# A change to a kernel

A Trainium2 kernel in Tile for eight cores. Each change is traced through the code before it is run; then its result is given, and at the end why.

## The inputs

From the reference program:

~~~python
kernel_name = 'mk_adj_resnorm_d2_adj_256_a046ff'
def setup_float32(seed: int = 0):
    np.random.seed(seed)
    _w = jnp.asarray
    def _rec_inputs():
        import jax
        import jax.numpy as jnp
        _gk = jax.random.key(0)
        x = -0.0003929 + 0.9999 * jax.random.normal(jax.random.fold_in(_gk, 1), (16, 1024, 256), jnp.float32)
        _w = (1.0 + jnp.arange(1024, dtype=jnp.float32)) ** -0.5
        _w = _w / _w.mean()
        _pij = jnp.clip(0.03125 * _w[:, None] * _w[None, :], 0.0, 1.0)
        _a = jax.random.uniform(jax.random.fold_in(_gk, 2), (1024, 1024)) < _pij
        _a = jnp.logical_or(_a, jnp.swapaxes(_a, -1, -2))
        _a = jnp.logical_or(_a, jnp.eye(1024, dtype=bool))
        _af = _a.astype(jnp.float32)
        _af = _af * jax.random.uniform(jax.random.fold_in(_gk, 3), (1024, 1024), jnp.float32, 0.05, 1)
        adj = _af
        return x, adj
    x, adj = _rec_inputs()
    def _L0_gnn_setup():
        import jax, jax.numpy as jnp
        import numpy as np
        EPS = 1e-05
        def _batchnorm(x, gamma, beta):
            mu = jnp.mean(x, axis=0)
            var = jnp.var(x, axis=0)
            return (x - mu) * jax.lax.rsqrt(var + EPS) * gamma + beta
        key = jax.random.key(0)
        ks = jax.random.split(key, 4)
        b, n, d, h, o = (32, 2048, 256, 512, 256)
        features = jax.random.normal(ks[0], (b, n, d), dtype=jnp.float32)
        A = jax.random.uniform(ks[1], (n, n), dtype=jnp.float32)
        lim1 = float(np.sqrt(6.0 / (d + h)))
        W1 = jax.random.uniform(ks[2], (h, d), minval=-lim1, maxval=lim1, dtype=jnp.float32)
        b1 = jnp.zeros((h,), jnp.float32)
        lim2 = float(np.sqrt(6.0 / (h + o)))
        W2 = jax.random.uniform(ks[3], (o, h), minval=-lim2, maxval=lim2, dtype=jnp.float32)
        b2 = jnp.zeros((o,), jnp.float32)
        g1 = jnp.ones((h,), jnp.float32)
        be1 = jnp.zeros((h,), jnp.float32)
        g2 = jnp.ones((o,), jnp.float32)
        be2 = jnp.zeros((o,), jnp.float32)
        return {'features': features, 'A': A, 'W1': W1, 'b1': b1, 'g1': g1, 'be1': be1, 'W2': W2, 'b2': b2, 'g2': g2, 'be2': be2}
    _L0_gnn_all = _L0_gnn_setup()
    _L0_gnn_in = {k: v for k, v in _L0_gnn_all.items() if k in ('W1', 'b1', 'g1', 'be1', 'W2', 'b2', 'g2', 'be2', )}
    del _L0_gnn_all
    def _L1_gnn_setup():
        import jax, jax.numpy as jnp
        import numpy as np
        HEADS = 4
        key = jax.random.key(0)
        k1, k2, k3 = jax.random.split(key, 3)
        B, N, C = (16, 1024, 256)
        x = jax.random.normal(k1, (B, N, C), dtype=jnp.float32)
        para = jnp.ones((1, C, 32, 32), dtype=jnp.float32)
        adj = jax.random.normal(k2, (N, N), dtype=jnp.float32)
        kv_w = jax.random.normal(k3, (C, 2 * C), dtype=jnp.float32) * 0.02
        return {'x': x, 'para': para, 'adj': adj, 'kv_w': kv_w}
    _L1_gnn_all = _L1_gnn_setup()
    _L1_gnn_in = {k: v for k, v in _L1_gnn_all.items() if k in ('para', 'kv_w', )}
    del _L1_gnn_all
    return {
        "x": x,
        "adj": adj,
        "L0_gnn_W1": _L0_gnn_in["W1"],
        "L0_gnn_b1": _L0_gnn_in["b1"],
        "L0_gnn_g1": _L0_gnn_in["g1"],
        "L0_gnn_be1": _L0_gnn_in["be1"],
        "L0_gnn_W2": _L0_gnn_in["W2"],
        "L0_gnn_b2": _L0_gnn_in["b2"],
        "L0_gnn_g2": _L0_gnn_in["g2"],
        "L0_gnn_be2": _L0_gnn_in["be2"],
        "L1_gnn_para": _L1_gnn_in["para"],
        "L1_gnn_kv_w": _L1_gnn_in["kv_w"],
    }
def setup_inputs():
    return {k: jnp.asarray(v).astype(jnp.bfloat16) for k, v in setup_float32(0).items()}
~~~

## The kernel

This version passes the check below.

~~~python
import numpy as np
import concourse.bass as bass
from concourse import mybir
from concourse.replica_groups import PhysicalAddress, get_dma_mask_from_physical, logical_to_physical_core_id
from concourse.dve_ops import TENSOR_MUL_SAT
BF = mybir.dt.bfloat16
F32 = mybir.dt.float32
ALU = mybir.AluOpType
ACTF = mybir.ActivationFunctionType
NB = 2
N = 1024
C = 256
H = 512
HEADS = 4
EPS = 1e-5
SCALE = (1.0 + 1e-6) / (8.0 + 1e-6)
GROUPS = [list(range(8))]
def input_shard_spec():
    return {"x": (("core_a", "core_b", "hbm"), None, None)}
def kernel(tc, ins, outs):
    nc = tc.nc
    x_d, adj_d = ins["x"], ins["adj"]
    w1_d, w2_d = ins["L0_gnn_W1"], ins["L0_gnn_W2"]
    g1_d, be1_d = ins["L0_gnn_g1"], ins["L0_gnn_be1"]
    g2_d, be2_d = ins["L0_gnn_g2"], ins["L0_gnn_be2"]
    para_d, kvw_d = ins["L1_gnn_para"], ins["L1_gnn_kv_w"]
    out_d = outs[0]
    PE = mybir.EngineType.PE
    is0 = nc.sync.partition_id() == 0
    from contextlib import ExitStack
    with ExitStack() as st:
        sb = st.enter_context(tc.sbuf_pool(name="sb", bufs=1))
        ptp = st.enter_context(tc.sbuf_pool(name="ptp", bufs=8))
        small = st.enter_context(tc.sbuf_pool(name="small", bufs=4))
        nc.scalar.preload_act_table_set("natural_log_exp_and_others")
        ident = sb.tile([128, 128], BF, name="ident")
        nc.gpsimd.memset(ident[:], 0.0)
        nc.gpsimd.affine_select(
            out=ident[:], in_=ident[:], compare_op=ALU.not_equal, fill=1.0,
            base=0, pattern=[[-1, 128]], channel_multiplier=1,
        )
        ones = sb.tile([128, 128], BF, name="ones")
        nc.vector.memset(ones[:], 1.0)
        neg1 = sb.tile([128, 1], BF, name="neg1")
        nc.vector.memset(neg1[:], -1.0)
        epst = sb.tile([128, 1], F32, name="epst")
        nc.vector.memset(epst[:], EPS)
        onef = sb.tile([128, 1], F32, name="onef")
        nc.vector.memset(onef[:], 1.0)
        rsum = sb.tile([128, 8], F32, name="rsum")
        nc.vector.memset(rsum[:], 0.0)
        warmt = sb.tile([128, 512], BF, name="warmt")
        nc.vector.memset(warmt[:], 0.0)
        adj = sb.tile([128, 8, N], BF, name="adj")
        adj_v = adj_d[:, :].rearrange("(j p) m -> p j m", p=128)
        for j in range(8):
            nc.sync.dma_start(out=adj[:, j, :], in_=adj_v[:, j, :])
        x = sb.tile([128, NB, 8, C], BF, name="x")
        for b in range(NB):
            nc.sync.dma_start(out=x[:, b], in_=x_d[b, :, :].rearrange("(j p) c -> p j c", p=128))
        w1 = sb.tile([128, 4, C], BF, name="w1")
        nc.sync.dma_start(out=w1[:], in_=w1_d[:, :].rearrange("(j p) c -> p j c", p=128))
        w2 = sb.tile([128, 2, H], BF, name="w2")
        nc.sync.dma_start(out=w2[:], in_=w2_d[:, :].rearrange("(j p) c -> p j c", p=128))
        gbr = sb.tile([12, 128], BF, name="gbr")
        nc.sync.dma_start(out=gbr[0:4, :], in_=g1_d[:].rearrange("(j p) -> j p", p=128))
        nc.sync.dma_start(out=gbr[4:8, :], in_=be1_d[:].rearrange("(j p) -> j p", p=128))
        nc.sync.dma_start(out=gbr[8:10, :], in_=g2_d[:].rearrange("(j p) -> j p", p=128))
        nc.sync.dma_start(out=gbr[10:12, :], in_=be2_d[:].rearrange("(j p) -> j p", p=128))
        kvw = sb.tile([128, 2, H], BF, name="kvw")
        nc.sync.dma_start(out=kvw[:], in_=kvw_d[:, :].rearrange("(j p) c -> p j c", p=128))
        para = sb.tile([128, 2, N], BF, name="para")
        nc.sync.dma_start(
            out=para[:],
            in_=para_d[:, :, :, :].rearrange("o (j p) a b -> p (o j) (a b)", p=128),
        )
        every = sb.tile([128, 8, NB, 8, C], BF, name="every")
        st1 = sb.tile([128, 4, 3], F32, name="st1")
        st1a = sb.tile([128, 8, 4, 3], F32, name="st1a")
        st2 = sb.tile([128, 2, 3], F32, name="st2")
        st2a = sb.tile([128, 8, 2, 3], F32, name="st2a")
        nc.gpsimd.memset(st1[:], 1.0)
        nc.gpsimd.memset(st2[:], 1.0)
        cc = st.enter_context(tc.collective(
            replica_groups=GROUPS, shared_outs=[st1a[:], st2a[:], every[:]], sems=11,
        ))
        bns1 = sb.tile([128, 4, NB * 2, 6], F32, name="bns1")
        bns2 = sb.tile([128, 2, NB * 2, 6], F32, name="bns2")
        z = sb.tile([128, NB, 2, N], BF, name="z")
        h2 = [sb.tile([128, 4, N], BF, name=f"h2{b}", tag=f"h2{b}") for b in range(2)]
        gb = sb.tile([128, 12], F32, name="gb")
        def bn_coef(sta, nj, g_ap, be_ap, tag):
            mv = sb.tile([128, nj, 2], F32, name="mv" + tag)
            for j in range(nj):
                nc.vector.bn_aggr(out=mv[:, j, :], in_=sta[:, :, j, :])
            rs = sb.tile([128, nj], F32, name="rs" + tag)
            nc.scalar.activation(out=rs[:], in_=mv[:, :, 1], func=ACTF.Ln, bias=epst[:])
            nc.scalar.activation(out=rs[:], in_=rs[:], func=ACTF.Exp, scale=-0.5)
            s = sb.tile([128, nj], F32, name="s" + tag)
            nc.vector.tensor_mul(out=s[:], in0=rs[:], in1=g_ap)
            t = sb.tile([128, nj], F32, name="t" + tag)
            nc.vector.tensor_mul(out=t[:], in0=mv[:, :, 0], in1=s[:])
            nc.vector.tensor_sub(out=t[:], in0=be_ap, in1=t[:])
            return s, t
        with tc.psum_pool(name="p0", bufs=8) as p0, tc.manual_schedule(engines={PE}):
            def bank(shape, dt, name):
                return p0.tile(shape, dt, name=name, tag="b")
            def warm(n):
                pwm = bank([128, 512], F32, "pwm")
                for _ in range(n):
                    nc.tensor.matmul(pwm[:], lhsT=ones[:], rhs=warmt[:], start=True, stop=True)
            adjTs = [sb.tile([128, 4, N], BF, name=f"adjT{i}", tag=f"adjT{i}") for i in range(2)]
            dI = sb.tile([128, 8, 128], BF, name="dI")
            pd = bank([128, 8], F32, "pd")
            warm(5)
            for j in range(8):
                nc.gpsimd.tensor_mul(out=dI[:, j, :], in0=adj[:, j, j * 128:(j + 1) * 128], in1=ident[:])
            def rowsum(j):
                for k in range(8):
                    nc.tensor.matmul(pd[:, j:j + 1], lhsT=adjTs[k // 4][:, k % 4, j * 128:(j + 1) * 128],
                                     rhs=ones[:, 0:1], start=False, stop=False, skip_group_check=True)
            NACT = 5
            for j in range(8):
                js = slice(j * 128, (j + 1) * 128)
                pts2 = []
                for i in range(2):
                    pt = bank([128, 4, 128], BF, "pt")
                    for k in range(4):
                        kk = i * 4 + k
                        nc.tensor.transpose(pt[:, k, :], adj[:, j, kk * 128:(kk + 1) * 128], ident[:])
                    if i == 0 or j < 6:
                        nc.vector.tensor_copy(out=adjTs[i][:, :, js], in_=pt[:])
                    else:
                        nc.scalar.copy(out=adjTs[i][:, :, js], in_=pt[:])
                for i in range(8):
                    nc.tensor.matmul(pd[:, i:i + 1], lhsT=adj[:, j, i * 128:(i + 1) * 128], rhs=ones[:, 0:1],
                                     start=(i == 0 and j == 0), stop=False, skip_group_check=True)
                if j < NACT:
                    nc.scalar.activation(out=z[:, 0, 0, :], in_=adj[:, j, :], func=ACTF.Copy, accum_out=rsum[:, j:j + 1])
                if j > 0:
                    nc.tensor.matmul(pd[:, j - 1:j], lhsT=dI[:, j - 1, :], rhs=neg1[:],
                                     start=False, stop=False, skip_group_check=True)
                if j - 1 >= NACT:
                    rowsum(j - 1)
            nc.tensor.matmul(pd[:, 7:8], lhsT=dI[:, 7, :], rhs=neg1[:], start=False, stop=False,
                             skip_group_check=True)
            for k in range(8):
                nc.tensor.matmul(pd[:, 7:8], lhsT=adjTs[k // 4][:, k % 4, 7 * 128:8 * 128], rhs=ones[:, 0:1],
                                 start=False, stop=(k == 7), skip_group_check=True)
            warm(3)
            for j in range(8):
                dg = adjTs[j // 4][:, j % 4, j * 128:(j + 1) * 128]
                nc.gpsimd.tensor_add(out=dg, in0=dg, in1=ident[:])
            dinv = sb.tile([128, 8], F32, name="dinv")
            nc.vector.tensor_add(out=dinv[:], in0=pd[:], in1=rsum[:])
            nc.scalar.activation(out=dinv[:], in_=dinv[:], func=ACTF.Ln, bias=onef[:])
            nc.scalar.activation(out=dinv[:], in_=dinv[:], func=ACTF.Exp, scale=-0.5)
            xs = sb.tile([128, NB, 8, C], BF, name="xs", tag="B")
            def scale_x(b, j, eng):
                if eng == 0:
                    nc.vector.tensor_scalar(out=xs[:, b, j, :], in0=x[:, b, j, :], scalar1=dinv[:, j:j + 1],
                                            scalar2=None, op0=ALU.mult)
                else:
                    nc.scalar.activation(out=xs[:, b, j, :], in_=x[:, b, j, :], func=ACTF.Copy,
                                         scale=dinv[:, j:j + 1])
            for j in range(8):
                scale_x(0, j, 1 if j % 3 == 2 else 0)
            dd = sb.tile([128, 8, 128], BF, name="dd")
            for i in range(8):
                nc.vector.tensor_scalar(out=dd[:, i, :], in0=ident[:], scalar1=dinv[:, i:i + 1], scalar2=None,
                                        op0=ALU.mult)
            for j in range(8):
                scale_x(1, j, 1 if j % 3 == 2 else 0)
            dbc = sb.tile([128, N], F32, name="dbc")
            aggT = sb.tile([128, NB, 2, N], BF, name="aggT", tag="C")
            hb = sb.tile([128, NB, 4, N], BF, name="hb", tag="A")
            w1T = sb.tile([128, 2, H], BF, name="w1T")
            w2T = sb.tile([128, 4, C], BF, name="w2T")
            def agg(b, dh, hf, mid=None):
                cs = slice(hf * 512, (hf + 1) * 512)
                pa = bank([128, 512], F32, "pa")
                for k in range(8):
                    nc.tensor.matmul(pa[:], lhsT=xs[:, b, k, dh * 128:(dh + 1) * 128],
                                     rhs=adjTs[k // 4][:, k % 4, cs], start=(k == 0), stop=(k == 7))
                if mid is not None:
                    mid()
                nc.vector.tensor_mul(out=aggT[:, b, dh, cs], in0=pa[:], in1=dbc[:, cs])
            def bcast_dinv():
                for hf in range(2):
                    pb = bank([128, 512], F32, "pb")
                    for q in range(4):
                        nc.tensor.matmul(pb[:, q * 128:(q + 1) * 128], lhsT=ones[:], rhs=dd[:, hf * 4 + q, :],
                                         start=(q == 0), stop=(q == 3), skip_group_check=True)
                    nc.scalar.copy(out=dbc[:, hf * 512:(hf + 1) * 512], in_=pb[:])
            def w_trans():
                pw = bank([128, 2, 4, 128], BF, "pw")
                for j in range(4):
                    for k in range(2):
                        nc.tensor.transpose(pw[:, k, j, :], w1[:, j, k * 128:(k + 1) * 128], ident[:])
                nc.scalar.copy(out=w1T[:], in_=pw[:].rearrange("p k j q -> p k (j q)"))
                pw2 = bank([128, 4, 2, 128], BF, "pw2")
                for j in range(2):
                    for k in range(4):
                        nc.tensor.transpose(pw2[:, k, j, :], w2[:, j, k * 128:(k + 1) * 128], ident[:])
                nc.scalar.copy(out=w2T[:], in_=pw2[:].rearrange("p k j q -> p k (j q)"))
                pgb = bank([128, 12], BF, "pgb")
                nc.tensor.transpose(pgb[:], gbr[:], ident[0:12, 0:12])
                nc.vector.tensor_copy(out=gb[:], in_=pgb[:])
            def lin1(b, hf):
                cs = slice(hf * 512, (hf + 1) * 512)
                for j in range(4):
                    ph = bank([128, 512], F32, "ph")
                    for k in range(2):
                        nc.tensor.matmul(ph[:], lhsT=w1T[:, k, j * 128:(j + 1) * 128], rhs=aggT[:, b, k, cs],
                                         start=(k == 0), stop=(k == 1))
                    nc.vector.bn_stats(out=bns1[:, j, b * 2 + hf, :], in_=ph[:])
                    nc.scalar.copy(out=hb[:, b, j, cs], in_=ph[:])
            agg(0, 0, 0, bcast_dinv)
            agg(0, 1, 0)
            w_trans()
            agg(0, 0, 1)
            lin1(0, 0)
            agg(0, 1, 1)
            agg(1, 0, 0)
            lin1(0, 1)
            agg(1, 1, 0)
            agg(1, 0, 1)
            lin1(1, 0)
            agg(1, 1, 1)
            warm(2)
            lin1(1, 1)
            warm(14)
            for j in range(4):
                nc.vector.bn_aggr(out=st1[:, j, 1:3], in_=bns1[:, j].rearrange("p a s -> p (a s)"))
            inc = cc.remote_dma_broadcast_einops(st1a[:], st1[:], remote_sem=cc.sems[0],
                                                 repeat="R p j s -> S p R j s")
            cc.wait_inc(cc.sems[0], inc, acquire=[st1a[:]])
            s1, t1 = bn_coef(st1a, 4, gb[:, 0:4], gb[:, 4:8], "1")
            def relu1(b, j, eng):
                if eng:
                    nc.scalar.activation(out=h2[b][:, j, :], in_=hb[:, b, j, :], func=ACTF.Relu,
                                         bias=t1[:, j:j + 1], scale=s1[:, j:j + 1])
                else:
                    nc.vector.tensor_scalar(out=h2[b][:, j, :], in0=hb[:, b, j, :], scalar1=s1[:, j:j + 1],
                                            scalar2=t1[:, j:j + 1], op0=ALU.mult, op1=ALU.add)
                    nc.vector.tensor_scalar(out=h2[b][:, j, :], in0=h2[b][:, j, :], scalar1=0.0, scalar2=None,
                                            op0=ALU.max)
            for b in range(NB):
                for j in range(4):
                    relu1(b, j, j % 2)
                pos = [[bank([128, 512], F32, "po") for hf in range(2)] for o in range(2)]
                if b == 0:
                    order = [(k, o, hf) for k in range(4) for o in range(2) for hf in range(2)]
                else:
                    order = [(k, o, hf) for o in range(2) for hf in range(2) for k in range(4)]
                for k, o, hf in order:
                    nc.tensor.matmul(pos[o][hf][:], lhsT=w2T[:, k, o * 128:(o + 1) * 128],
                                     rhs=h2[b][:, k, hf * 512:(hf + 1) * 512],
                                     start=(k == 0), stop=(k == 3))
                for o in range(2):
                    for hf in range(2):
                        nc.vector.bn_stats(out=bns2[:, o, b * 2 + hf, :], in_=pos[o][hf][:])
                        nc.scalar.copy(out=z[:, b, o, hf * 512:(hf + 1) * 512], in_=pos[o][hf][:])
            for j in range(2):
                nc.vector.bn_aggr(out=st2[:, j, 1:3], in_=bns2[:, j].rearrange("p a s -> p (a s)"))
            inc = cc.remote_dma_broadcast_einops(st2a[:], st2[:], remote_sem=cc.sems[1],
                                                 repeat="R p j s -> S p R j s")
            cc.wait_inc(cc.sems[1], inc, acquire=[st2a[:]])
            s2, t2 = bn_coef(st2a, 2, gb[:, 8:10], gb[:, 10:12], "2")
        x1 = sb.tile([128, NB, 8, C], BF, name="x1", tag="adjT1")
        x1T = sb.tile([128, NB, 2, N], BF, name="x1T", tag="C")
        kT = sb.tile([128, NB, 2, N], BF, name="kT", tag="h20")
        qT = sb.tile([128, NB, 2, N], BF, name="qT", tag="B")
        va = sb.tile([128, NB, 8, HEADS, 65], BF, name="va", tag="h21")
        nc.gpsimd.memset(va[:, :, :, :, 64:65], 1.0)
        outb = sb.tile([128, NB, 8, C], BF, name="outb", tag="adjT0")
        mvo = sb.tile([128, NB, 8, 2], F32, name="mvo")
        y1 = sb.tile([128, 8, C], F32, name="y1", tag="A")
        ps = st.enter_context(tc.psum_pool(name="ps", bufs=3))
        pp = st.enter_context(tc.psum_pool(name="pp", bufs=1))
        st.enter_context(tc.manual_schedule(engines={PE, mybir.EngineType.DVE, mybir.EngineType.Activation}))
        def big(shape, dt, name):
            return ps.tile(shape, dt, name=name, tag="ps")
        def one(shape, dt, name):
            return pp.tile(shape, dt, name=name, tag="pre")
        def evict(out, in_, eng):
            if eng:
                nc.scalar.copy(out=out, in_=in_)
            else:
                nc.vector.tensor_copy(out=out, in_=in_)
        def rstd(r, var_ap):
            nc.scalar.activation(out=r[:], in_=var_ap, func=ACTF.Ln, bias=epst[:])
            nc.scalar.activation(out=r[:], in_=r[:], func=ACTF.Exp, scale=-0.5)
        def stats(src, mv_aps, tag):
            n = len(mv_aps)
            bns = small.tile([128, n, 6], F32, name="bns" + tag)
            for i in range(n):
                nc.vector.bn_stats(out=bns[:, i, :], in_=src(i))
                if i > 0:
                    nc.vector.bn_aggr(out=mv_aps[i - 1], in_=bns[:, i - 1, :])
            nc.vector.bn_aggr(out=mv_aps[n - 1], in_=bns[:, n - 1, :])
        def norm_dve(out, in_, mean, r):
            nc.vector.tensor_scalar(out=out, in0=in_, scalar1=mean, scalar2=r, op0=ALU.subtract, op1=ALU.mult)
        def bn2_apply(b, o, cs, eng):
            if eng:
                nc.scalar.activation(out=z[:, b, o, cs], in_=z[:, b, o, cs], func=ACTF.Identity,
                                     scale=s2[:, o:o + 1], bias=t2[:, o:o + 1])
            else:
                nc.vector.tensor_scalar(out=z[:, b, o, cs], in0=z[:, b, o, cs], scalar1=s2[:, o:o + 1],
                                        scalar2=t2[:, o:o + 1], op0=ALU.mult, op1=ALU.add)
        def y_x(py, b, j0, nb):
            for i in range(nb):
                nc.tensor.matmul(py[:, i, :], lhsT=ident[:], rhs=x[:, b, j0 + i, :], start=(i % 2 == 0), stop=False,
                                 skip_group_check=True)
        def y_z(py, b, j0, nb, first=False):
            for i in range(nb):
                for o in range(2):
                    nc.tensor.matmul(py[:, i, o * 128:(o + 1) * 128],
                                     lhsT=z[:, b, o, (j0 + i) * 128:(j0 + i + 1) * 128],
                                     rhs=ident[:], start=(first and i % 2 == 0 and o == 0),
                                     stop=(i % 2 == 1 and o == 1), skip_group_check=True)
        def t_mm(pt, b, j0, nj, at=0):
            for cb in range(2):
                for jj in range(nj):
                    nc.tensor.transpose(pt[:, cb, at + jj, :], x1[:, b, j0 + jj, cb * 128:(cb + 1) * 128], ident[:])
        def t_ev(pt, b, j0, nj, eng, at=0):
            evict(x1T[:, b, :, j0 * 128:(j0 + nj) * 128].rearrange("p c (j q) -> p c j q", q=128),
                  pt[:, :, at:at + nj, :], eng)
        def k_mm(pk, b, cb, c0, cn, at):
            for k in range(2):
                nc.tensor.matmul(pk[:, at:at + cn], lhsT=kvw[:, k, cb * 128:(cb + 1) * 128],
                                 rhs=x1T[:, b, k, c0:c0 + cn], start=(k == 0 and at == 0), stop=(k == 1),
                                 skip_group_check=True)
        def k_piece(b, cb, hf):
            pk = one([128, 512], F32, "pk")
            k_mm(pk, b, cb, hf * 512, 512, 0)
            evict(kT[:, b, cb, hf * 512:(hf + 1) * 512], pk[:], 0)
        def k_pair(b, hf):
            pk = big([128, 2, 512], F32, "pkb")
            for cb in range(2):
                k_mm(pk[:, cb, :], b, cb, hf * 512, 512, 0)
            evict(kT[:, b, :, hf * 512:(hf + 1) * 512], pk[:], 0)
        def v_piece(b, j0):
            pv = one([128, 2, C], F32, "pv")
            for i in range(2):
                for k in range(2):
                    nc.tensor.matmul(pv[:, i, :], lhsT=x1T[:, b, k, (j0 + i) * 128:(j0 + i + 1) * 128],
                                     rhs=kvw[:, k, C:2 * C], start=(i == 0 and k == 0),
                                     stop=(i == 1 and k == 1), skip_group_check=True)
            nc.vector.tensor_copy(out=va[:, b, j0:j0 + 2, :, 0:64],
                                  in_=pv[:].rearrange("p j (h d) -> p j h d", h=4))
        def v_quad(b, j0):
            pv = big([128, 4, C], F32, "pv4")
            for i in range(4):
                for k in range(2):
                    nc.tensor.matmul(pv[:, i, :], lhsT=x1T[:, b, k, (j0 + i) * 128:(j0 + i + 1) * 128],
                                     rhs=kvw[:, k, C:2 * C], start=(i % 2 == 0 and k == 0),
                                     stop=(i % 2 == 1 and k == 1), skip_group_check=True)
            nc.vector.tensor_copy(out=va[:, b, j0:j0 + 4, :, 0:64],
                                  in_=pv[:].rearrange("p j (h d) -> p j h d", h=4))
        def g_mm(pg, b, c, nc_, ks):
            for k in ks:
                for cb in range(2):
                    nc.tensor.matmul(pg[:, cb, :], lhsT=x1[:, b, k, cb * 128:(cb + 1) * 128],
                                     rhs=adj[:, k, c * 128:(c + nc_) * 128],
                                     start=(k == 0 and cb == 0), stop=(k == 7 and cb == 1), skip_group_check=True)
        def g_fin(pg, b, c, nc_):
            cs = slice(c * 128, (c + nc_) * 128)
            nc.vector.custom_op(TENSOR_MUL_SAT, out=qT[:, b, :, cs], in0=pg[:], in1=para[:, :, cs],
                                s0=3.0e38, s1=0.0)
        H0, H1 = slice(0, 512), slice(512, 1024)
        def prologue():
            py = [big([128, 4, C], F32, "py") for _ in range(2)]
            for hf in range(2):
                y_x(py[hf], 0, hf * 4, 4)
            pwm = one([128, 512], F32, "pwm2")
            for _ in range(5):
                nc.tensor.matmul(pwm[:], lhsT=ones[:], rhs=warmt[:], start=True, stop=True)
            bn2_apply(0, 0, H0, 0)
            bn2_apply(0, 1, H0, 0)
            bn2_apply(0, 0, H1, 1)
            bn2_apply(0, 1, H1, 1)
            mv = [small.tile([128, 4, 2], F32, name="mvP") for _ in range(2)]
            r = [small.tile([128, 4], F32, name="rP") for _ in range(2)]
            ng = small.tile([128, 4], F32, name="ng")
            nm = small.tile([128, 4], F32, name="nm")
            for hf in range(2):
                y_z(py[hf], 0, hf * 4, 4)
                stats(lambda i: py[hf][:, i, :], [mv[hf][:, i, :] for i in range(4)], "P")
                if hf == 0:
                    nc.gpsimd.tensor_scalar(out=ng[:], in0=mv[0][:, :, 0], scalar1=-1.0, scalar2=0.0,
                                            op0=ALU.mult, op1=ALU.add)
                    rstd(r[0], mv[0][:, :, 1])
                    nc.gpsimd.tensor_mul(out=nm[:], in0=ng[:], in1=r[0][:])
            for _ in range(8):
                nc.tensor.matmul(pwm[:], lhsT=ones[:], rhs=warmt[:], start=True, stop=True)
            def apply_a(i):
                nc.scalar.activation(out=x1[:, 0, i, :], in_=py[0][:, i, :], func=ACTF.Identity,
                                     scale=r[0][:, i:i + 1], bias=nm[:, i:i + 1])
            apply_a(0)
            apply_a(1)
            rstd(r[1], mv[1][:, :, 1])
            pt = big([128, 2, 4, 128], BF, "ptP")
            pg = one([128, 2, 256], F32, "pgP")
            t_mm(pt, 0, 0, 2, 0)
            t_ev(pt, 0, 0, 2, 0, 0)
            g_mm(pg, 0, 0, 2, (0, 1))
            apply_a(2)
            apply_a(3)
            for i in range(4):
                norm_dve(x1[:, 0, 4 + i, :], py[1][:, i, :], mv[1][:, i, 0:1], r[1][:, i:i + 1])
            t_mm(pt, 0, 2, 2, 2)
            t_ev(pt, 0, 2, 2, 1, 2)
            g_mm(pg, 0, 0, 2, (2, 3))
            pk = big([128, 2, 512], F32, "pkP")
            for cb in range(2):
                k_mm(pk[:, cb, :], 0, cb, 0, 256, 0)
            g_mm(pg, 0, 0, 2, (4, 5))
            for cb in range(2):
                k_mm(pk[:, cb, :], 0, cb, 256, 256, 256)
            g_mm(pg, 0, 0, 2, (6, 7))
            for cb in range(2):
                evict(kT[:, 0, cb, 0:512], pk[:, cb, :], 1)
            g_fin(pg, 0, 0, 2)
        ov = out_d[:, :, :].rearrange("(r b) (j p) c -> p r b j c", b=NB, p=128)
        piece = [2]
        def send(b, c0, n):
            js = slice(c0, c0 + n)
            s = cc.sems[piece[0]]
            piece[0] += 1
            for arm in tc.SwitchCoreId([mybir.EngineType.Pool]):
                r = arm.logical % 8
                dst = logical_to_physical_core_id(arm.logical - r)
                if r:
                    pa = PhysicalAddress.from_phys(dst)
                    cc.remote_dma(every[:, r, b, js, :], outb[:, b, js, :], remote_sem=s, pid=pa.pnc,
                                  routing_id=pa.rid, dma_engine_mask=get_dma_mask_from_physical(arm.pa.phys, dst))
                else:
                    tot = sum(get_dma_mask_from_physical(logical_to_physical_core_id(arm.logical + i),
                                                         dst).bit_count() for i in range(1, 8))
                    cc.wait_inc(s, tot, acquire=[every[:, 1:, b, js, :]])
            nc.sync.dma_start(out=ov[:, 0, b, js, :], in_=outb[:, b, js, :], cond=is0, cond_hint=True)
            for j in range(c0, c0 + n):
                nc.sync.dma_start(out=ov[:, 1:, b, j, :], in_=every[:, 1:, b, j, :], cond=is0, cond_hint=True)
        due = {}
        def at(g, kind, fn):
            due.setdefault((g, kind), []).append(fn)
        def run_due(g, kind):
            for fn in due.pop((g, kind), []):
                fn()
        def y_piece(g, q):
            b = 1
            py = one([128, 2, C], F32, "py1")
            y_z(py, b, q * 2, 2, True)
            nc.vector.tensor_add(out=y1[:, q * 2:q * 2 + 2, :], in0=py[:], in1=x[:, b, q * 2:q * 2 + 2, :])
            mv = small.tile([128, 2, 2], F32, name="mvY")
            r = small.tile([128, 2], F32, name="rY")
            at(g, "end", lambda: stats(lambda i: y1[:, q * 2 + i, :], [mv[:, i, :] for i in range(2)], "Y"))
            at(g + 1, "act", lambda: rstd(r, mv[:, :, 1]))
            def fin():
                for i in range(2):
                    norm_dve(x1[:, b, q * 2 + i, :], y1[:, q * 2 + i, :], mv[:, i, 0:1], r[:, i:i + 1])
            at(g + 2, "dve", fin)
        def t_piece(b, half):
            pt = one([128, 2, 4, 128], BF, "pt1")
            t_mm(pt, b, half * 4, 4)
            t_ev(pt, b, half * 4, 4, 0)
        pgs = {}
        def ga(b, c):
            pgs[0] = one([128, 2, 256], F32, "pgL")
            g_mm(pgs[0], b, c, 2, range(4))
        def gb_(b, c):
            g_mm(pgs[0], b, c, 2, range(4, 8))
            g_fin(pgs[0], b, c, 2)
        def gg(b, c):
            ga(b, c)
            gb_(b, c)
        T, K, V, V4 = t_piece, k_piece, v_piece, v_quad
        fill = {
            0: ([(T, 0, 1), (V4, 0, 0)], [(K, 0, 0, 1)]),
            1: ([(K, 0, 1, 1)], [(V, 0, 4)]),
            2: ([(V, 0, 6)], []),
            3: ([(gg, 0, 2)], []),
            4: (["y0"], []),
            5: (["y1"], ["y2"]),
            6: ([(ga, 0, 4)], []),
            7: ([(gb_, 0, 4)], []),
            8: (["y3"], [(T, 1, 0)]),
            9: ([(ga, 0, 6)], []),
            10: ([(gb_, 0, 6)], [(K, 1, 0, 0)]),
            11: ([(T, 1, 1)], [(K, 1, 1, 0)]),
            12: ([(V, 1, 0)], []),
            13: ([(V, 1, 2)], []),
            14: ([(ga, 1, 0)], []),
            15: ([(gb_, 1, 0)], []),
            16: ([(K, 1, 0, 1)], []),
            17: ([(K, 1, 1, 1)], [(V, 1, 4)]),
            18: ([(V, 1, 6)], []),
            19: ([(gg, 1, 2)], []),
            22: ([(ga, 1, 4)], []),
            23: ([(gb_, 1, 4)], []),
            26: ([(ga, 1, 6)], []),
            27: ([(gb_, 1, 6)], []),
        }
        def do_fill(g, item):
            if isinstance(item, str):
                y_piece(g, int(item[1:]))
            else:
                item[0](*item[1:])
        y2s = {}
        def fin(g, b, c, acc):
            rc = small.tile([128, 4], F32, name="rc")
            nc.vector.reciprocal(out=rc[:], in_=acc[:, :, 64])
            y2 = small.tile([128, 4, 64], F32, name="y2")
            y2f = y2[:].rearrange("p h d -> p (h d)")
            y2s[c] = y2f
            final = b == NB - 1 and c == 7
            single = b == NB - 1 and c >= 6
            if final:
                for h in range(4):
                    nc.vector.scalar_tensor_tensor(out=y2[:, h, :], in0=acc[:, h, 0:64], scalar=rc[:, h:h + 1],
                                                   in1=x1[:, b, c, h * 64:(h + 1) * 64], op0=ALU.mult, op1=ALU.add)
            else:
                nc.vector.tensor_mul(out=y2[:], in0=acc[:, :, 0:64],
                                     in1=rc[:].unsqueeze(2).to_broadcast([128, 4, 64]))
                nc.gpsimd.tensor_add(out=y2f, in0=y2f, in1=x1[:, b, c, :])
            cs = [c] if single else [c - 1, c]
            r = small.tile([128, 2], F32, name="rB")
            def s1_():
                stats(lambda i: y2f, [mvo[:, b, c, :]], "B")
            def s2_():
                rstd(r[:, 0:len(cs)], mvo[:, b, cs[0]:cs[0] + len(cs), 1])
            def s3_():
                for i, cx in enumerate(cs):
                    norm_dve(outb[:, b, cx, :], y2s[cx], mvo[:, b, cx, 0:1], r[:, i:i + 1])
                send(b, cs[0], len(cs))
            if final:
                s1_()
                s2_()
                s3_()
                return
            at(g + 1, "dve", s1_)
            if single or c % 2 == 1:
                at(g + 2, "act", s2_)
                at(g + 2, "end", s3_)
        pts = {}
        accs = {}
        def s_unit(u):
            b, c, mp = u
            pS = big([128, 2, 4, 128], F32, "pS")
            for mm in range(2):
                m = mp * 2 + mm
                for pr in range(2):
                    for a in range(2):
                        nc.tensor.matmul(pS[:, a, mm * 2 + pr, :],
                                         lhsT=kT[a * 64:(a + 1) * 64, b, pr, m * 128:(m + 1) * 128],
                                         rhs=qT[a * 64:(a + 1) * 64, b, pr, c * 128:(c + 1) * 128],
                                         start=(mm == 0 and pr == 0), stop=(mm == 1 and pr == 1),
                                         skip_group_check=True)
            pT = ptp.tile([128, 2, 4, 128], BF, name="pT")
            nc.scalar.activation(out=pT[:], in_=pS[:], func=ACTF.Exp, scale=SCALE)
            pts[u] = pT
        def pv_unit(g, u):
            b, c, mp = u
            if mp == 0:
                accs[0] = pp.tile([128, 4, 65], F32, name="acc", tag="acc")
            acc = accs[0]
            pT = pts.pop(u)
            for mm in range(2):
                m = mp * 2 + mm
                for pr in range(2):
                    for a in range(2):
                        h = pr * 2 + a
                        nc.tensor.matmul(acc[:, h, :], lhsT=pT[:, a, mm * 2 + pr, :], rhs=va[:, b, m, h, :],
                                         start=(mp == 0 and mm == 0 and h == 0),
                                         stop=(mp == 3 and mm == 1 and h == 3), skip_group_check=True)
            if mp == 3:
                fin(g, b, c, acc)
        sseq = []
        for b in range(NB):
            for c in (0, 1):
                sseq += [(b, c, 0), (b, c, 1)]
            for c in (0, 1):
                sseq += [(b, c, 2), (b, c, 3)]
            sseq += [(b, c, mp) for c in range(2, 8) for mp in range(4)]
        pseq = [(b, c, mp) for b in range(NB) for c in range(8) for mp in range(4)]
        NG = len(sseq) // 2
        prologue()
        for o in range(2):
            nc.gpsimd.tensor_scalar(out=z[:, 1, o, :], in0=z[:, 1, o, :], scalar1=s2[:, o:o + 1],
                                    scalar2=t2[:, o:o + 1], op0=ALU.mult, op1=ALU.add)
        issued, ip = set(), 0
        for g in range(NG + 4):
            avail = set(issued)
            if g < NG:
                for u in sseq[2 * g:2 * g + 2]:
                    s_unit(u)
                    issued.add(u)
            run_due(g, "act")
            todo = []
            while ip < len(pseq) and pseq[ip] in avail and len(todo) < 3:
                todo.append(pseq[ip])
                ip += 1
            before, after = fill.get(g, ([], []))
            run_due(g, "dve")
            for item in before:
                do_fill(g, item)
            for u in todo:
                pv_unit(g, u)
            for item in after:
                do_fill(g, item)
            run_due(g, "end")
        assert ip == len(pseq) and not due, (ip, due.keys())
~~~

## The check

Each version is built for the chip and then run in the instruction-level simulator with its race detector on. The run must end, and the outputs must be finite and agree with the reference within bounds. A version can fail by a data race, a semaphore race, a deadlock, NaN or inf, wrong values, a read of memory that it has not written, or a refusal by the build. The simulator fills memory that was never written with NaN and refuses most reads of bytes that still belong to an earlier tile. Tile gives a tile its slot at its first write; tiles of one tag take their slots in the order in which the code first writes them, while other ready work may be reordered; a deadlock over slots is found when the kernel is built.

## Change 1, to the kernel above

~~~diff
--- before.py
+++ after.py
@@ -13,6 +13,7 @@
 H = 512
 HEADS = 4
 EPS = 1e-5
+RC_MIN, RC_MAX = 1e-25, 1e25
 SCALE = (1.0 + 1e-6) / (8.0 + 1e-6)
 GROUPS = [list(range(8))]
 def input_shard_spec():
@@ -81,8 +82,10 @@
         st2a = sb.tile([128, 8, 2, 3], F32, name="st2a")
         nc.gpsimd.memset(st1[:], 1.0)
         nc.gpsimd.memset(st2[:], 1.0)
+        flag_all = sb.tile([128, 8, 1], BF, name="flag_all")
+        redo = nc.dram_tensor("redo", [128, 8, NB, 8, C], BF)
         cc = st.enter_context(tc.collective(
-            replica_groups=GROUPS, shared_outs=[st1a[:], st2a[:], every[:]], sems=11,
+            replica_groups=GROUPS, shared_outs=[st1a[:], st2a[:], every[:], flag_all[:], redo[:]], sems=13,
         ))
         bns1 = sb.tile([128, 4, NB * 2, 6], F32, name="bns1")
         bns2 = sb.tile([128, 2, NB * 2, 6], F32, name="bns2")
@@ -508,9 +511,17 @@
             else:
                 item[0](*item[1:])
         y2s = {}
+        rcs = sb.tile([128, NB * 8, HEADS], F32, name="rcs")
+        rcc = sb.tile([128, NB * 8, HEADS], F32, name="rcc")
+        flag = sb.tile([128, 1], BF, name="flag")
+        def out_of_range():
+            nc.vector.tensor_scalar(out=rcc[:], in0=rcs[:], scalar1=RC_MIN, scalar2=RC_MAX, op0=ALU.max, op1=ALU.min)
+            nc.vector.tensor_tensor(out=rcc[:], in0=rcc[:], in1=rcs[:], op=ALU.not_equal)
+            nc.vector.tensor_reduce(out=flag[:], in_=rcc[:].rearrange("p i h -> p (i h)"), op=ALU.max,
+                                    axis=mybir.AxisListType.X)
         def fin(g, b, c, acc):
-            rc = small.tile([128, 4], F32, name="rc")
-            nc.vector.reciprocal(out=rc[:], in_=acc[:, :, 64])
+            rc = rcs[:, b * 8 + c, :]
+            nc.vector.reciprocal(out=rc, in_=acc[:, :, 64])
             y2 = small.tile([128, 4, 64], F32, name="y2")
             y2f = y2[:].rearrange("p h d -> p (h d)")
             y2s[c] = y2f
@@ -518,11 +529,11 @@
             single = b == NB - 1 and c >= 6
             if final:
                 for h in range(4):
-                    nc.vector.scalar_tensor_tensor(out=y2[:, h, :], in0=acc[:, h, 0:64], scalar=rc[:, h:h + 1],
+                    nc.vector.scalar_tensor_tensor(out=y2[:, h, :], in0=acc[:, h, 0:64], scalar=rcs[:, b * 8 + c, h:h + 1],
                                                    in1=x1[:, b, c, h * 64:(h + 1) * 64], op0=ALU.mult, op1=ALU.add)
             else:
                 nc.vector.tensor_mul(out=y2[:], in0=acc[:, :, 0:64],
-                                     in1=rc[:].unsqueeze(2).to_broadcast([128, 4, 64]))
+                                     in1=rc.unsqueeze(2).to_broadcast([128, 4, 64]))
                 nc.gpsimd.tensor_add(out=y2f, in0=y2f, in1=x1[:, b, c, :])
             cs = [c] if single else [c - 1, c]
             r = small.tile([128, 2], F32, name="rB")
@@ -537,6 +548,7 @@
             if final:
                 s1_()
                 s2_()
+                out_of_range()
                 s3_()
                 return
             at(g + 1, "dve", s1_)
@@ -611,3 +623,53 @@
                 do_fill(g, item)
             run_due(g, "end")
         assert ip == len(pseq) and not due, (ip, due.keys())
+        inc = cc.remote_dma_broadcast_einops(flag_all[:], flag[:], remote_sem=cc.sems[11], repeat="R p f -> S p R f")
+        cc.wait_inc(cc.sems[11], inc, acquire=[flag_all[:]])
+        pf = one([128, 8], F32, "pf")
+        nc.tensor.matmul(pf[:], lhsT=ones[:], rhs=flag_all[:].rearrange("p r f -> p (r f)"), start=True, stop=True)
+        anyf = sb.tile([1, 1], mybir.dt.int32, name="anyf")
+        nc.vector.tensor_reduce(out=anyf[:], in_=pf[0:1, :], op=ALU.max, axis=mybir.AxisListType.X)
+        unsafe = nc.values_load(anyf[0:1, 0:1], min_val=0, max_val=128)
+        with tc.If(unsafe != 0):
+            for b in range(NB):
+                for c in range(8):
+                    y2 = small.tile([128, C], F32, name="y2f")
+                    for h in range(HEADS):
+                        a, pr = h % 2, h // 2
+                        ar = slice(a * 64, (a + 1) * 64)
+                        pS = big([128, 2, 512], F32, "pSf")
+                        for i in range(2):
+                            nc.tensor.matmul(pS[:, i, :], lhsT=qT[ar, b, pr, c * 128:(c + 1) * 128],
+                                             rhs=kT[ar, b, pr, i * 512:(i + 1) * 512], start=True, stop=True)
+                        mx = small.tile([128, 1], F32, name="mx")
+                        nc.vector.tensor_reduce(out=mx[:], in_=pS[:].rearrange("p i m -> p (i m)"), op=ALU.max,
+                                                axis=mybir.AxisListType.X)
+                        nc.vector.tensor_scalar(out=mx[:], in0=mx[:], scalar1=-SCALE, scalar2=None, op0=ALU.mult)
+                        pr_ = ptp.tile([128, N], BF, name="pf_", tag="pT")
+                        nc.scalar.activation(out=pr_[:], in_=pS[:].rearrange("p i m -> p (i m)"), func=ACTF.Exp,
+                                             scale=SCALE, bias=mx[:])
+                        pt = one([128, 8, 128], BF, "ptf")
+                        for m in range(8):
+                            nc.tensor.transpose(pt[:, m, :], pr_[:, m * 128:(m + 1) * 128], ident[:])
+                        pT = ptp.tile([128, 8, 128], BF, name="pTf", tag="pT")
+                        nc.vector.tensor_copy(out=pT[:], in_=pt[:])
+                        acc = pp.tile([128, 65], F32, name="accf", tag="acc")
+                        for m in range(8):
+                            nc.tensor.matmul(acc[:], lhsT=pT[:, m, :], rhs=va[:, b, m, h, :],
+                                             start=(m == 0), stop=(m == 7))
+                        rc = small.tile([128, 1], F32, name="rcf")
+                        nc.vector.reciprocal(out=rc[:], in_=acc[:, 64:65])
+                        nc.vector.scalar_tensor_tensor(out=y2[:, h * 64:(h + 1) * 64], in0=acc[:, 0:64],
+                                                       scalar=rc[:], in1=x1[:, b, c, h * 64:(h + 1) * 64],
+                                                       op0=ALU.mult, op1=ALU.add)
+                    mv = small.tile([128, 2], F32, name="mvf")
+                    r = small.tile([128, 1], F32, name="rf")
+                    stats(lambda i: y2[:], [mv[:]], "F")
+                    rstd(r, mv[:, 1:2])
+                    norm_dve(outb[:, b, c, :], y2[:], mv[:, 0:1], r[:])
+            inc = cc.remote_dma_broadcast_einops(redo[:], outb[:], remote_sem=cc.sems[12],
+                                                 repeat="R p b j c -> S p R b j c")
+            cc.wait_inc(cc.sems[12], inc, acquire=[redo[:]])
+            for b in range(NB):
+                for j in range(8):
+                    nc.sync.dma_start(out=ov[:, :, b, j, :], in_=redo[:, :, b, j, :], cond=is0, cond_hint=True)
~~~

### Trace

1. The diff, hunk by hunk.
- `RC_MIN, RC_MAX` are new constants.
- `flag_all` [128,8,1] BF is a new SBUF tile in `sb`. `redo` is a DRAM tensor. Both join `shared_outs`, and `sems` goes from 11 to 13.
- `rcs` and `rcc` [128,16,4] F32 and `flag` [128,1] BF are new in `sb`. `out_of_range` is three DVE operations. `rc` leaves `small` and becomes a slice of `rcs`.
- The final `scalar_tensor_tensor` and the `tensor_mul` take their scalars from `rcs`.
- `out_of_range()` runs in the final `fin`.
- The tail holds a flag broadcast on `sems[11]`, a matmul into `pf` (tag "pre"), `anyf`, `values_load`, and `tc.If` with a softmax fallback. The fallback uses `big`, `one`, tag "acc", tag "pT" and new names in `small`, then a broadcast to `redo` on `sems[12]` and output DMAs.

2. Semaphores. `piece` starts at 2. Batch 0 sends at c=1,3,5,7 (four sends). Batch 1 sends at 1,3,5 and then 6 and 7 singly (five sends). That is nine sends on indices 2 to 10. Indices 11 and 12 are new and each is used once, so 13 is exact.

3. `rcs` coverage. `fin` writes index `b*8+c`: 0 on the first call, 7 at the end of batch 0, 15 on the last. `pseq` is in order, so all 16 rows precede `out_of_range()` in the final call. Producers and consumer are all on DVE in code order, and Tile adds the waits. No byte of `rcs` is read unwritten.

4. Does the flag come up spuriously? Clamping an fp32 value in range returns it unchanged, so `not_equal` gives 0. Typical exponents `SCALE*s` are of order a few, with larger ones for hub columns; 1e-25 would need a sum near e^57. The flag is expected to be 0, and the fallback should be skipped at run time. It must still be built.

5. Flag path. `flag` is written by DVE as bf16 by a max, which is not an accumulation. The broadcast pattern `R p f -> S p R f` has the shape of the one for `st1a`, and the wait acquires `flag_all`. The matmul contracts 128 partitions of ones, giving counts 0 to 128 per rank. `anyf` reduces [1,8] from PSUM to an int32 SBUF word, which is legal for VectorE and within the limits given to `values_load`. Every core gathers the same eight flags, so all branch alike and the collective inside the `If` cannot be entered by only some cores.

6. PSUM. `ps` is 3 slots × 2 banks = 6, "pre" is 1 and "acc" is 1, which makes 8. `pSf` [128,2,512] F32 is 2 banks. `ptf` [128,8,128] BF is 2048 bytes, one bank. `accf` is 260 bytes. Each score matmul fills one bank by itself. Nothing grows.

7. Fallback operands. `lhsT=qT[ar,...]` and `rhs=kT[ar,...]` share start partition 0 or 64. Tag "pT" tiles are 2048 bytes like the original, so `ptp` stays at 8 × 2048.

8. SBUF total before the change, in bytes per partition, padded to 32. `ident`, `ones` 512; `neg1`, `epst`, `onef`, `rsum` 128; `warmt` 1024; running 1664. `adj` 16384, `x` 8192: 26240. `w1`, `w2` 4096, `gbr` 256, `kvw` 2048, `para` 4096: 36736. `every` 8·2·8·256·2 = 65536: 102272. `st1` 64, `st1a` 384, `st2` 32, `st2a` 192, `bns1` 384, `bns2` 192: 103520. `z` 8192, tag h20 8192, tag h21 8320 (the size of `va`), `gb` 64: 128288. adjT0 and adjT1 16384, `dI` 2048, `dinv` 32: 146752. Tag B 8192, `dd` 2048, `dbc` 4096, tag C 8192, tag A 16384: 185664. `w1T`, `w2T` 4096, eight coefficient tiles 256, `mvo` 128: 190144. `ptp` 16384: 206528.

9. `small`, four slots per tag: bnsP 384, mvP, rP, ng, nm, mvY, rY 128 each (768), bnsY 256, rc 128, y2 4096, rB 128, bnsB 128. That is 5888, and the total is 212416. The Trainium skill's SBUF page gives about 208 KiB usable per partition after the descriptor scratch, 212992 bytes. The passing kernel has 576 bytes to spare, consistent with its having built.

10. What the change adds. In `sb`: `flag_all` 32, `rcs` 256, `rcc` 256, `flag` 32, `anyf` 32, which is 608. Removing `rc` from `small` returns 128. In `small`: `y2f` 1024 × 4 = 4096, and mx, rcf, mvf, rf and bnsF 128 each = 640. Net growth is 608 − 128 + 4736 = 5216, giving 217632. That is 4640 bytes over 212992.

11. Does tag sharing close this? If an unnamed tag followed the Python variable instead of the `name=`, `y2f` would share with `y2`, and the total would fit. The code speaks against it: `pT = ptp.tile(..., name="pTf", tag="pT")` states a tag its variable would already have given, and helpers build names such as `"bns" + tag` to keep tiles apart. With the name as tag, `y2f` is a fresh set of four slots. Dropping the padding would not help either, since it recovers far less than 4640 bytes across these small tiles.

12. Could lifetimes close it? `sb`, `ptp` and `small` are entered on the same `ExitStack` and stay open to the end of the kernel, so no pool's space returns before the fallback. The fallback sits in a conditional, but its slots are reserved at build time whether or not it runs.

13. Remaining places. The `ov` writes from `redo` overlap earlier `ov` writes on the same tensor, which Tile orders by access history. `redo` is fully written by eight ranks before its acquire. Behaviour of a collective inside `tc.If` is not settled by the printed lines.

14. Weighing. Run-time logic closes: the flag gather is uniform and the fallback should be skipped. The space sum does not close, exceeding the stated usable size by about 4.5 KiB, and it is met first, at the build. The forecast is a refusal for lack of SBUF space, with the default tag rule and the approximate limit as the uncertainty.

Verdict before the run: the build refuses it (chance of passing: 32 in 100).

### Result

The version was refused by the build.

~~~text
ValueError: Not enough space for pool "small" with 10.25 kb per partition, max_allocated=0 in MemoryType.SB. There was 5.5625 kb per partition left
Pool allocated at kernel.py:44
~~~

## Trying a fix

Step 10 found it: `small` asks for 10.25 KiB, exactly 5888 − 128 + 4736 = 10496 bytes, and 5.5625 KiB (5696) is left, 4800 short. Sharing the `y2` slots returns 4096 bytes; `dd` can share dead `dI`'s slot, returning 2048.

~~~diff
--- before.py
+++ after.py
@@ -114,5 +114,5 @@
                     nc.tensor.matmul(pwm[:], lhsT=ones[:], rhs=warmt[:], start=True, stop=True)
             adjTs = [sb.tile([128, 4, N], BF, name=f"adjT{i}", tag=f"adjT{i}") for i in range(2)]
-            dI = sb.tile([128, 8, 128], BF, name="dI")
+            dI = sb.tile([128, 8, 128], BF, name="dI", tag="dI")
             pd = bank([128, 8], F32, "pd")
             warm(5)
@@ -169,5 +169,5 @@
             for j in range(8):
                 scale_x(0, j, 1 if j % 3 == 2 else 0)
-            dd = sb.tile([128, 8, 128], BF, name="dd")
+            dd = sb.tile([128, 8, 128], BF, name="dd", tag="dI")
             for i in range(8):
                 nc.vector.tensor_scalar(out=dd[:, i, :], in0=ident[:], scalar1=dinv[:, i:i + 1], scalar2=None,
@@ -523,5 +523,5 @@
             rc = rcs[:, b * 8 + c, :]
             nc.vector.reciprocal(out=rc, in_=acc[:, :, 64])
-            y2 = small.tile([128, 4, 64], F32, name="y2")
+            y2 = small.tile([128, 4, 64], F32, name="y2", tag="y2")
             y2f = y2[:].rearrange("p h d -> p (h d)")
             y2s[c] = y2f
@@ -634,5 +634,5 @@
             for b in range(NB):
                 for c in range(8):
-                    y2 = small.tile([128, C], F32, name="y2f")
+                    y2 = small.tile([128, C], F32, name="y2f", tag="y2")
                     for h in range(HEADS):
                         a, pr = h % 2, h // 2
~~~

`small` falls to 6400 bytes against 5696 + 2048 = 7744, leaving 1344. `dd` needs `dinv`, which follows the last matmul on `dI`, so that sharing adds no cycle. The fallback's `y2` tiles follow every earlier use of their four slots. The remaining risk is a fault hidden behind the space refusal, chiefly the collective inside `tc.If` or its scheduling under `manual_schedule`. Chance of passing: 77 in 100.

The patched version passed the check.

The run confirms that the pools now fit and that the whole program, fallback included, builds and passes; it does not show that the fallback ran, and the patched version was not run on a chip. The patch cures the fault and keeps the whole change. Neither sharing was tested alone; by the sum, both are needed. It gives up separate slots for `y2f`; `dd` already waited for `dI`'s last matmul through `dinv`.

## Why change 1 failed

The rule, from the message and the trace's sum, is that pools open together must fit together at build time. Each tag takes its largest padded tile times `bufs`, and tiles named differently without a shared tag take separate slots, inside `tc.If` too. Before the change no such branch existed, and `small` at 5888 bytes fitted in what `sb` and `ptp` left.

On a chip. The build refuses this version, so no program exists and nothing reaches a chip.

The trace in hindsight. Steps 9 to 12 decided it: the terms for `small` hold exactly.

Step 10 is false in "4640 bytes over 212992": the message's figures give 4800. Steps 8 and 10 leave 212992 − 207136 = 5856, against 5696 reported, so 160 bytes are missing from the total or from the assumed limit; nothing printed shows which. Step 9's "576 bytes to spare" inherits this: 5696 + 608 − 5888 gives 416, if the 160 bytes were already there. Step 14's "about 4.5 KiB" inherits it too: 4800 bytes is about 4.7 KiB.

Step 11's doubt about the default tag is settled: 10496 needs separate slots for `y2f`.

Step 13's open point is settled as far as the build goes: the patched version has its collective inside `tc.If` and passed. Whether step 4 is right that the fallback is skipped, the result does not show.

To carry over. When a change adds a rarely taken branch to a kernel whose SBUF is nearly full, count its tiles times the pool's `bufs`, under their own names unless a tag is shared, since the build reserves them whether or not the branch runs.
